# A change to a kernel

A Trainium2 kernel in raw Bass. Each change is traced through the code before it is run; then its result is given, and at the end why.

## The inputs

From the reference program:

~~~python
kernel_name = 'mk_xattn_ffn_d4_seqx_r4_9c0a28'
~~~

The reference program's inputs, by name, type and shape:

~~~text
x: float32 [2, 1024, 256]
ctx_512: float32 [2, 77, 128]
L0_xattn_Wq: float32 [256, 256]
L0_xattn_bq: float32 [256]
L0_xattn_Wk: float32 [128, 256]
L0_xattn_bk: float32 [256]
L0_xattn_Wv: float32 [128, 256]
L0_xattn_bv: float32 [256]
L0_xattn_Wo: float32 [256, 256]
L0_xattn_bo: float32 [256]
L0_ffn_router_indices: int32 [512, 2]
L0_ffn_routing_weights: float32 [512, 8]
L0_ffn_gate_up_proj: float32 [8, 256, 512]
L0_ffn_gate_up_proj_bias: float32 [8, 512]
L0_ffn_down_proj: float32 [8, 256, 256]
L0_ffn_down_proj_bias: float32 [8, 256]
L1_xattn_ln1_g: float32 [256]
L1_xattn_ln1_b: float32 [256]
L1_xattn_ln2_g: float32 [256]
L1_xattn_ln2_b: float32 [256]
L1_xattn_a1_wq: float32 [16, 256, 32]
L1_xattn_a1_wk: float32 [16, 256, 32]
L1_xattn_a1_wv: float32 [16, 256, 32]
L1_xattn_a1_li1_w: float32 [512, 256]
L1_xattn_a1_li1_b: float32 [256]
L1_xattn_a1_lnx_g: float32 [256]
L1_xattn_a1_lnx_b: float32 [256]
L1_xattn_a1_lny_g: float32 [256]
L1_xattn_a1_lny_b: float32 [256]
L1_xattn_a1_ln3_g: float32 [256]
L1_xattn_a1_ln3_b: float32 [256]
L1_xattn_a1_li2_w: float32 [256, 1024]
L1_xattn_a1_li2_b: float32 [1024]
L1_xattn_a1_li3_w: float32 [1024, 256]
L1_xattn_a1_li3_b: float32 [256]
L1_xattn_a2_wq: float32 [16, 256, 32]
L1_xattn_a2_wk: float32 [16, 128, 32]
L1_xattn_a2_wv: float32 [16, 128, 32]
L1_xattn_a2_li1_w: float32 [512, 256]
L1_xattn_a2_li1_b: float32 [256]
L1_xattn_a2_lnx_g: float32 [256]
L1_xattn_a2_lnx_b: float32 [256]
L1_xattn_a2_lny_g: float32 [128]
L1_xattn_a2_lny_b: float32 [128]
L1_xattn_a2_ln3_g: float32 [256]
L1_xattn_a2_ln3_b: float32 [256]
L1_xattn_a2_li2_w: float32 [256, 1024]
L1_xattn_a2_li2_b: float32 [1024]
L1_xattn_a2_li3_w: float32 [1024, 256]
L1_xattn_a2_li3_b: float32 [256]
L1_ffn_w_g: float32 [256, 8]
L1_ffn_c_fc: float32 [8, 256, 1024]
L1_ffn_c_proj: float32 [8, 1024, 256]
L2_xattn_Wq: float32 [256, 256]
L2_xattn_Wkv: float32 [512, 128]
L2_xattn_Wo: float32 [256, 256]
L2_ffn_wqkv: float32 [2, 256, 1536]
L2_ffn_q_scale: float32 [2, 64]
L2_ffn_k_scale: float32 [2, 64]
L2_ffn_wo: float32 [2, 512, 256]
L2_ffn_ln_g: float32 [2, 256]
L2_ffn_ln_b: float32 [2, 256]
L2_ffn_w1: float32 [2, 256, 1364]
L2_ffn_b1: float32 [2, 1364]
L2_ffn_w2: float32 [2, 682, 256]
L2_ffn_b2: float32 [2, 256]
L3_xattn_Wq: float32 [256, 256]
L3_xattn_bq: float32 [256]
L3_xattn_Wk: float32 [128, 256]
L3_xattn_bk: float32 [256]
L3_xattn_Wv: float32 [128, 256]
L3_xattn_bv: float32 [256]
L3_ffn_wg: float32 [256, 8]
L3_ffn_w1: float32 [8, 256, 1024]
L3_ffn_b1: float32 [8, 1024]
L3_ffn_w2: float32 [8, 1024, 256]
L3_ffn_b2: float32 [8, 256]
~~~

## The kernel

This version passes the check below. Parts that the changes do not touch are left out, as marked.

~~~python
from contextlib import ExitStack, contextmanager
import numpy as np
import concourse.bass as bass
from concourse import mybir
F32 = mybir.dt.float32
F32R = mybir.dt.float32r
BF16 = mybir.dt.bfloat16
I32 = mybir.dt.int32
U32 = mybir.dt.uint32
ALU = mybir.AluOpType
ACT = mybir.ActivationFunctionType
AX = mybir.AxisListType
P = 128
# ... lines 14 to 18 left out
D = 256
KD = D // P
# ... lines 21 to 30 left out
def after(n):
    return n + START
# ... lines 33 to 35 left out
def stage(nc, *names):
    with ExitStack() as held:
        sems = [held.enter_context(nc.semaphore(n)) for n in names]
        if sems:
            with nc.Block() as opening:
                @opening.sync
                def _(sp):
                    for s in sems:
                        sp.sem_clear(s)
                        sp.sem_inc(s, START)
        with nc.Block() as block:
            yield (block, *sems)
# ... lines 48 to 58 left out
def build_constants(nc, k, cols_dram, ctx_dram, x_dram):
    with stage(nc, "x_loaded", "vectors_loaded", "ctx_loaded", "pool_step", "ctx_turned", "ctx_copied", "ones_set") as (
# ... lines 61 to 113 left out
def row_norms(dve, step, src, norm, first, n):
# ... lines 115 to 117 left out
    before = step.n
    for u in range(n):
        ins = dve.bn_stats(stats[:, :, u], src[:, first + u, :])
# ... lines 121 to 126 left out
    step(dve.tensor_scalar(var, var, 1.0 / src.shape[2], EPS, ALU.mult, ALU.add))
# ... lines 128 to 135 left out
def normalise_group(dve, g, xn, src, norm, turned, normed):
    for u in range(GT):
# ... lines 138 to 140 left out
        if norm is None:
            dve.tensor_copy(xn[:, u, :], src[:, t, :]).then_inc(normed, 1)
        else:
            dve.tensor_scalar(xn[:, u, :], src[:, t, :], mean_of(norm, t), rstd_of(norm, t),
                              ALU.subtract, ALU.mult).then_inc(normed, 1)
def first_group(dve, norm_step, xn, src, norm, turned, normed, meanwhile=None):
    step = Chain(dve, norm_step)
    row_norms(dve, step, src, norm, 0, GT)
    normalise_group(dve, 0, xn, src, norm, turned, normed)
    if meanwhile is not None:
        meanwhile()
    row_norms(dve, step, src, norm, GT, T - GT)
# ... lines 153 to 165 left out
def copy_group(act, g, xT, psT, gains, turned, copied, xT_read, reads):
    for q in range(2):
# ... lines 168 to 171 left out
        for dst, gain in zip(xT, gains):
            out = dst[:, :, q * 2 * P:(q + 1) * 2 * P].rearrange("p c (u n) -> p c u n", n=P)
            if gain is None:
                act.activation(out, turned_pair, ACT.Copy).then_inc(copied, 1)
# ... lines 176 to 180 left out
def low_part(eng, low, whole, high):
    return eng.tensor_tensor(low, whole, high.bitcast(F32), ALU.subtract)
# ... lines 183 to 187 left out
def ffn(nc, k, src, acc, w1, w2, gain, b1, b2row, glu=False):
    F = w2.shape[0]
    blocks = [(f, min(P, F - f)) for f in range(0, F, P)]
    NB = len(blocks)
# ... lines 192 to 194 left out
    with ExitStack() as held:
        sb = tiles(nc, held)
        w1s, w1h, w1l = (sb(n, [P, KD, w1.shape[1]], t) for n, t in (("w1s", F32), ("w1h", F32R), ("w1l", F32R)))
        w2s, w2h, w2l = (sb(n, [P, NB, D], t) for n, t in (("w2s", F32), ("w2h", F32R), ("w2l", F32R)))
# ... lines 199 to 212 left out
        with stage(nc, "w1_loaded", "w2_loaded", "w_high", "w1_split", "w2_split", "normed", "turned", "copied", "x_high", "x_split",
                   "h_ready", "h_done", "h_high", "h_split", "gate_done", "y_ready", "y_added", "norm_step",
                   "bias_added") as (
                block, w1_loaded, w2_loaded, w_high, w1_split, w2_split, normed, turned, copied, x_high, x_split,
                h_ready, h_done, h_high, h_split, gate_done, y_ready, y_added, norm_step, bias_added):
            @block.sync
            def _(sp):
                sp.dma_start(w1s[:, :, :], w1.rearrange("(c p) f -> p c f", p=P)).then_inc(w1_loaded, 16)
                sp.dma_start(w2s[:, 0:full, :],
                             w2[0:full * P, :].rearrange("(c p) f -> p c f", p=P)).then_inc(w2_loaded, 16)
                if rest:
                    sp.dma_start(w2s[0:rest, full, :], w2[full * P:F, :]).then_inc(w2_loaded, 16)
# ... lines 225 to 227 left out
            def _(pe):
                def first_layer(out, j, f, m, at):
# ... lines 230 to 232 left out
                    mm.then_inc(h_ready, 1)
# ... lines 234 to 243 left out
                def output(g):
                    pe.wait_ge(w2_split, after(NW - 1))
                    pe.wait_ge(h_split, after((g + 1) * NB))
                    for u in range(GT):
# ... lines 248 to 252 left out
                        mm.then_inc(y_ready, 1)
# ... lines 254 to 262 left out
            def _(act):
                hidden = 2 * NB if glu else NB
                def body(g, last):
                    for j, (f, m) in enumerate(blocks):
                        if not glu:
                            act.wait_ge(h_ready, after(g * NB + (j + 1)))
# ... lines 269 to 271 left out
                        else:
                            act.wait_ge(h_ready, after(g * 2 * NB + (2 * j + 1)))
# ... lines 274 to 276 left out
                    if not last:
                        copy_group(act, g + 1, [xT], psT, [gain], turned, copied, h_ready, hidden)
                act.wait_ge(w1_loaded, after(16))
                act.activation(w1h[:, :, :], w1s[:, :, :], ACT.Copy).then_inc(w_high, 1)
                copy_group(act, 0, [xT], psT, [gain], turned, copied, h_ready, hidden)
                act.wait_ge(w2_loaded, after(w2_all))
                for p, c in w2_places:
                    act.activation(w2h[p, c, :], w2s[p, c, :], ACT.Copy).then_inc(w_high, 1)
                each_group(act, body)
            @block.vector
            def _(dve):
                def split_x(g):
# ... lines 289 to 291 left out
                    low_part(dve, xl[:, :, :], xT[:, :, :], xh[:, :, :]).then_inc(x_split, 1)
                def split_h(g, j, m):
# ... lines 294 to 296 left out
                    low_part(dve, hl[0:m, j, :], hw[0:m, j % RING, :], hh[0:m, j, :]).then_inc(h_split, 1)
                def body(g, last):
                    if not last:
                        normalise_group(dve, g + 1, xn, src, norm, turned, normed)
                    dve.wait_ge(y_ready, after(g * GT))
                    for j, (f, m) in enumerate(blocks):
                        if glu:
                            dve.wait_ge(h_ready, after(g * 2 * NB + (2 * j + 2)))
# ... lines 305 to 312 left out
                    for u in range(GT):
                        t = g * GT + u
                        dve.wait_ge(bias_added, after(T))
                        dve.wait_ge(y_ready, after(g * GT + (u + 1)))
                        dve.tensor_tensor(acc[:, t, :], psY[u % 2], acc[:, t, :], ALU.add).then_inc(y_added, 1)
                def split_w1():
                    dve.wait_ge(w_high, after(1))
                    low_part(dve, w1l[:, :, :], w1s[:, :, :], w1h[:, :, :]).then_inc(w1_split, 1)
                    split_x(0)
                first_group(dve, norm_step, xn, src, norm, turned, normed, split_w1)
                each_group(dve, body)
            @block.gpsimd
            def _(pool):
                for n, (p, c) in enumerate(w2_places):
                    pool.wait_ge(w_high, after(n + 2))
                    low_part(pool, w2l[p, c, :], w2s[p, c, :], w2h[p, c, :]).then_inc(w2_split, 1)
                with pool.Fori(0, T) as t:
                    if acc is src:
                        pool.wait_ge(normed, after(t + 1))
                    pool.tensor_tensor(acc[:, t, :], acc[:, t, :], b2s[:, :], ALU.add).then_inc(bias_added, 1)
def project(nc, k, src, gains, turned_jobs, row_jobs, loads):
    with ExitStack() as held:
        sb = tiles(nc, held)
# ... lines 336 to 345 left out
        with stage(nc, "w_loaded", "normed", "turned", "copied", "feat_ready", "feat_out", "row_ready", "row_out",
                   "norm_step") as (
                block, w_loaded, normed, turned, copied, feat_ready, feat_out, row_ready, row_out, norm_step):
            @block.sync
            def _(sp):
                for dst, weights in loads:
                    sp.dma_start(dst, weights).then_inc(w_loaded, 16)
            @block.tensor
            def _(pe):
# ... lines 355 to 371 left out
                pe.wait_ge(w_loaded, after(16 * len(loads)))
                each_group(pe, body)
            @block.scalar
            def _(act):
                last_read, n = (row_ready, NR) if NR else (feat_ready, NF)
                def body(g, last):
                    for j, (w, a, dst, u, f) in enumerate(rows):
                        act.wait_ge(row_ready, after(g * NR + (j + 1)))
                        act.activation(dst[:, 4 * f:4 * f + 4, bass.ds(g * GT + u, 1), :].rearrange("p a t n -> p (a t) n"),
                                       k.ps[:, 5 + j % RING, :].rearrange("p (a n) -> p a n", a=4),
                                       ACT.Copy).then_inc(row_out, 1)
# ... lines 383 to 387 left out
            def _(dve):
                def body(g, last):
                    if not last:
                        normalise_group(dve, g + 1, xn, src, norm, turned, normed)
# ... lines 392 to 396 left out
                first_group(dve, norm_step, xn, src, norm, turned, normed)
# ... lines 398 to 408 left out
def cross_attention(nc, k, d, srcT, QT, O, wk, wv, bk, bvrow, scale):
# ... lines 410 to 413 left out
    with ExitStack() as held:
        sb = tiles(nc, held)
# ... lines 416 to 418 left out
        with ExitStack() as prep:
# ... lines 420 to 424 left out
            with stage(nc, "wk_loaded", "wv_loaded", "zeroed", "rep_made", "k_ready", "k_out", "v_ready", "v_out") as (
# ... lines 426 to 504 left out
        with stage(nc, "pads_zeroed", "q_staged", "s_ready", "shifted", "exp_done", "pt_ready", "pt_copied",
# ... lines 506 to 561 left out
            def _(act):
# ... lines 563 to 567 left out
                def copy_pt(it, c):
                    act.wait_ge(pt_ready, after(it * IT + (c + 1)))
                    act.wait_ge(o_ready, after(it * IT + (c - 1)))
                    act.activation(pT[:, c % 2, :, :].rearrange("p a n -> p (a n)"),
                                   psPT.rearrange("p a n -> p (a n)")[:, 0:5 * P], ACT.Copy).then_inc(pt_copied, 1)
# ... lines 573 to 612 left out
def out_project(nc, k, O, w, brow, add_to, also=None):
    NB = w.shape[0] // P
    with ExitStack() as held:
        sb = tiles(nc, held)
# ... lines 617 to 620 left out
        with stage(nc, "w_loaded", "o_staged", "turned", "copied", "y_ready", "y_added", "summed") as (
                block, w_loaded, o_staged, turned, copied, y_ready, y_added, summed):
            @block.sync
            def _(sp):
                sp.dma_start(ws[:, :, :], w.rearrange("(c p) f -> p c f", p=P)).then_inc(w_loaded, 16)
                if brow is not None:
                    sp.dma_start(bs[:, :], brow).then_inc(w_loaded, 16)
# ... lines 628 to 636 left out
            def _(pe):
                pe.wait_ge(w_loaded, after(32 if brow is not None else 16))
                with pe.Fori(0, T // 2) as i:
# ... lines 640 to 645 left out
                    for u in range(2):
# ... lines 647 to 653 left out
                        mm.then_inc(y_ready, 1)
            @block.scalar
            def _(act):
                with act.Fori(0, T // 2) as i:
                    act.wait_ge(y_ready, after(2 * i))
                    for u in range(2):
                        act.wait_ge(turned, after(2 * i + (u + 1)))
                        act.activation(OT[:, u, :], k.ps[:, u, 0:NB * P], ACT.Copy).then_inc(copied, 1)
            @block.vector
            def _(dve):
                with dve.Fori(0, T // 2) as i:
                    for u in range(2):
                        t = 2 * i + u
                        dve.wait_ge(y_ready, after(2 * i + (u + 1)))
# ... lines 668 to 676 left out
def normalise_context(nc, k, gain, yT):
    with ExitStack() as held:
        sb = tiles(nc, held)
        norm = sb("norm", [P, 11, BATCH])
        cn = sb("cn", [P, BATCH, IMG])
        with stage(nc, "norm_step", "normed", "turned") as (block, norm_step, normed, turned):
# ... lines 683 to 702 left out
def cross_layer(nc, k, d, src, add_to, also, wq, bq, wk, bk, wv, bvrow, wo, borow, gain, ctxT):
    W = 16 * d
    with ExitStack() as outer:
        O = tiles(nc, outer)("O", [P, W // P, T, P])
        with ExitStack() as held:
            sb = tiles(nc, held)
            QT = sb("QT", [P, W // P, TOK])
            with ExitStack() as front:
                wqs = tiles(nc, front)("wqs", [P, KD, W])
                project(nc, k, src, [gain], [(wqs, 0, QT, bq, 1.0)], [],
# ... lines 713 to 724 left out
def self_attention(nc, k, QT, KT, V):
    QB = TB
    NB = BATCH * (16 // HG)
# ... lines 728 to 730 left out
    UNITS = [(h, q) for h in range(HG) for q in range(QB)]
    NU = len(UNITS)
# ... lines 733 to 736 left out
    with ExitStack() as held:
        sb = tiles(nc, held)
# ... lines 739 to 745 left out
        with stage(nc, "split_done", "even_stacked", "odd_stacked", "s_ready", "max_done", "exp_done", "masked",
# ... lines 747 to 751 left out
            def _(sp):
# ... lines 753 to 761 left out
                with sp.Fori(0, NB - 1) as it:
                    for h in range(2, HG + 2):
                        sp.wait_ge(max_done, after(it * NU + QB * (h - 1)))
                        stack(it, h)
                for h in range(2, HG):
                    sp.wait_ge(s_ready, after((NB - 1) * NU + QB * (h - 1)))
                    stack(NB - 1, h)
            @block.gpsimd
            def _(pool):
                with pool.Fori(0, NB) as it:
                    for n, (h, q) in enumerate(UNITS):
                        pool.wait_ge(exp_done, after(it * NU + (n + 1)))
# ... lines 774 to 776 left out
            def _(pe):
                def scores(it, n):
                    h, q = UNITS[n % NU]
                    if q == 0:
                        pe.wait_ge(stacked[h % 2], after(LOAD * 2 * it + LOAD * (n // QB // 2 + 1)))
                    pe.wait_ge(exp_done, after(it * NU + (n - 1)))
# ... lines 783 to 786 left out
                def turn(it, n):
                    q = UNITS[n][1]
                    pe.wait_ge(masked, after(it * NU + (n + 1)))
                    pe.wait_ge(near_copied, after(it * NU + n))
# ... lines 791 to 800 left out
                def values(it, n):
                    h, q = UNITS[n]
                    pe.wait_ge(near_copied, after(it * NU + (n + 1)))
                    if q < HALF:
                        pe.wait_ge(far_copied, after(it * NW + wide_before(n + 1)))
                    pe.wait_ge(o_done, after(it * NU + (n - 1)))
# ... lines 807 to 810 left out
                def units(it, last):
                    for n in range(NU):
                        if n + 2 < NU or not last:
# ... lines 814 to 817 left out
                    values(it, NU - 1)
# ... lines 819 to 824 left out
            def _(act):
                def exps(it, n):
                    act.wait_ge(max_done, after(it * NU + (n + 1)))
                    act.wait_ge(o_done, after(it * NU + (n - 3)))
# ... lines 829 to 831 left out
                def copy_near(it, n):
                    near = min(HALF, QB - UNITS[n][1]) * P
                    act.wait_ge(o_ready, after(it * NU + (n - 1)))
                    act.wait_ge(near_turned, after(it * NU + (n + 1)))
                    act.activation(pT[:, n % 2, 0:near], k.ps[:, 4, 0:near], ACT.Copy).then_inc(near_copied, 1)
                def units(it, last):
                    for n in range(NU):
                        if n + 1 < NU or not last:
# ... lines 840 to 846 left out
            def _(dve):
                def split(it):
                    for j, src in ((0, QT), (2, KT)):
                        dve.tensor_scalar(parts[:, j, :].bitcast(I32), src[:, bass.ds(it * SEQ, SEQ)].bitcast(I32),
                                          HIGH_PART, None, ALU.bitwise_and).then_inc(split_done, 1)
                    dve.wait_ge(split_done, after(4 * it + 2))
                    for j, src in ((1, QT), (3, KT)):
                        dve.tensor_tensor(parts[:, j, :], src[:, bass.ds(it * SEQ, SEQ)], parts[:, j - 1, :],
                                          ALU.subtract).then_inc(split_done, 1)
                def maxima(it, n):
                    dve.wait_ge(s_ready, after(it * NU + (n + 1)))
                    dve.tensor_reduce(neg[:, n % 2:n % 2 + 1], k.ps[:, 2 * (n % 2):2 * (n % 2) + 2, :], AX.XY,
                                      ALU.max, negate=True).then_inc(max_done, 1)
                def copy_far(it, n):
                    near, far = HALF * P, (HALF - UNITS[n][1]) * P
                    dve.wait_ge(o_ready, after(it * NU + (n - 1)))
                    dve.wait_ge(far_turned, after(it * NW + wide_before(n + 1)))
                    dve.tensor_copy(pT[:, n % 2, near:near + far], k.ps[:, 5, 0:far]).then_inc(far_copied, 1)
                def normal(it, n):
                    h, q = UNITS[n]
                    dve.wait_ge(o_ready, after(it * NU + (n + 1)))
                    dve.reciprocal(inv[:, n % 2:n % 2 + 1], rs[:, n % 4:n % 4 + 1]).then_inc(inverse_done, 1)
                    dve.wait_ge(inverse_done, after(it * NU + (n + 1)))
                    dve.tensor_scalar(QT[:, bass.ds((it * QB + q) * P + h * SH, SH)], k.ps[:, 6 + n % 2, 0:SH],
                                      inv[:, n % 2:n % 2 + 1], None, ALU.mult).then_inc(o_done, 1)
                def units(it, last):
                    for n in range(NU):
                        if n == NU - QB - HALF and not last:
# ... lines 875 to 877 left out
                        if n + 2 < NU or not last:
# ... lines 879 to 883 left out
                    normal(it, NU - 1)
# ... lines 885 to 890 left out
def layer1_attention(nc, k, a):
    with ExitStack() as held:
        sb = tiles(nc, held)
# ... lines 894 to 898 left out
        with ExitStack() as outer:
            QT = tiles(nc, outer)("QT", [P, 4, TOK])
            with ExitStack() as inner:
                sb2 = tiles(nc, inner)
                KT, V = sb2("KT", [P, 4, TOK]), sb2("V", [P, 4, T, P])
                with ExitStack() as front:
                    sb3 = tiles(nc, front)
                    ws = [sb3(f"w{n}", [P, KD, 512]) for n in "qkv"]
                    project(nc, k, y,
                            [(k.col(A + "lnx_g"), k.col(A + "lnx_b")), (k.col(A + "lny_g"), k.col(A + "lny_b"))],
                            [(ws[0], 0, QT, None, float(SH) ** -0.5), (ws[1], 1, KT, None, 1.0)], [(ws[2], 1, V)],
                            [(w[:, :, :], turned_weights(a[A + n])) for w, n in zip(ws, ("wq", "wk", "wv"))])
# ... lines 911 to 924 left out
def add_rows(nc, k, rows):
    with stage(nc) as (block,):
# ... lines 927 to 929 left out
def layer_norm_rows(nc, k, src, dst, gain, a=None, keep=None):
    with ExitStack() as held:
        sb = tiles(nc, held)
# ... lines 933 to 935 left out
        with stage(nc, "gain_loaded", "norm_step", "scaled", "src_kept") as (
                block, gain_loaded, norm_step, scaled, src_kept):
            @block.sync
            def _(sp):
                if keep is not None:
                    sp.dma_start(keep, src[:, :, :].rearrange("p t d -> p (t d)")).then_inc(src_kept, 16)
# ... lines 942 to 947 left out
            def _(dve):
                step = Chain(dve, norm_step)
                row_norms(dve, step, src, norm, 0, T)
                if gain is not None:
                    dve.wait_ge(gain_loaded, after(32))
                for g in range(G):
                    for u in range(GT):
                        t = g * GT + u
                        if gain is None:
                            dve.tensor_scalar(dst[:, t, :], src[:, t, :], mean_of(norm, t), rstd_of(norm, t),
                                              ALU.subtract, ALU.mult)
                        else:
                            ins = dve.scalar_tensor_tensor(out=part[:, u, :], in0=src[:, t, :], scalar=mean_of(norm, t),
# ... lines 961 to 969 left out
def layer3_attention(nc, k, a):
    with ExitStack() as held:
        sb = tiles(nc, held)
# ... lines 973 to 975 left out
        with ExitStack() as front:
# ... lines 977 to 980 left out
            with stage(nc, "wk_loaded", "wv_loaded", "k_ready", "v_ready") as (
# ... lines 982 to 1013 left out
        with stage(nc, "q_staged", "s_ready", "max_done", "exp_done", "pt_ready", "pt_copied", "o_ready",
# ... lines 1015 to 1044 left out
            def _(act):
                with act.Fori(0, T // 2) as i:
# ... lines 1047 to 1051 left out
                    for u in range(2):
                        act.wait_ge(pt_ready, after(2 * i + (u + 1)))
                        act.activation(pT[0:CTX, u, :], k.ps[0:CTX, 2 + u, 0:P], ACT.Copy).then_inc(pt_copied, 1)
# ... lines 1055 to 1071 left out
def shift_rows(nc, k, x, h):
    H = D // 2
    with stage(nc, "zeroed", "moved", "copied") as (block, zeroed, moved, copied):
# ... lines 1075 to 1086 left out
def local_qkv(nc, k, a, layer, h, ws, bb, ab, QT, KT, V):
    with ExitStack() as held:
        sb = tiles(nc, held)
# ... lines 1090 to 1093 left out
        with stage(nc, "tables_loaded", "scaled") as (block, tables_loaded, scaled):
# ... lines 1095 to 1122 left out
        with stage(nc, "w_loaded", "normed", "turned", "copied", "qk_ready", "qk_out", "v_ready", "v_out", "squared",
                   "products", "summed", "ss_ready", "root_ready", "chain", "rotated", "qkt_ready", "qkt_out") as (
                block, w_loaded, normed, turned, copied, qk_ready, qk_out, v_ready, v_out, squared,
                products, summed, ss_ready, root_ready, chain, rotated, qkt_ready, qkt_out):
            @block.sync
            def _(sp):
                sp.dma_start(ws[:, :, :], turned_weights(a["L2_ffn_wqkv"][layer])).then_inc(w_loaded, 16)
# ... lines 1130 to 1142 left out
            def _(pe):
                def group(g):
                    turn_group(pe, g, k, xn, psT, normed, turned, copied, 1)
                    pe.wait_ge(w_loaded, after(16))
# ... lines 1147 to 1169 left out
            def _(act):
# ... lines 1171 to 1175 left out
                def tile(g, u):
                    act.wait_ge(qk_ready, after(g * GT + (u + 1)))
                    act.wait_ge(products, after(g * GT + (u - 1)))
                    act.activation(qk[:, u % 2, :, :], k.ps[:, 2 + 2 * (u % 2):4 + 2 * (u % 2), :],
                                   ACT.Copy).then_inc(qk_out, 1)
# ... lines 1181 to 1187 left out
                    act.activation(V[:, :, bass.ds(g * GT + u + 1, 1), :].rearrange("p a t n -> p (a t) n"),
                                   k.ps[:, 6, :].rearrange("p (a n) -> p a n", a=4), ACT.Copy).then_inc(v_out, 1)
                def copy_qk(g, u):
                    if isinstance(g, int) and (g, u) == (G - 1, GT - 2):
                        roots(G - 1, GT - 1)
                    for j, dst in enumerate((QT, KT)):
                        act.wait_ge(qkt_ready, after(g * 2 * GT + (2 * u + j + 1)))
                        at = (g * GT + u + 1) * P
                        act.activation(dst[:, :, bass.ds(at, P)], k.ps[:, 7, :].rearrange("p (c n) -> p c n", c=4),
                                       ACT.Copy).then_inc(qkt_out, 1)
# ... lines 1198 to 1246 left out
def local_attention(nc, k, QT, KT, V, O):
    HB = P // LD
    with ExitStack() as held:
        sb = tiles(nc, held)
# ... lines 1251 to 1256 left out
        with stage(nc, "pool_step") as (block, pool_step):
# ... lines 1258 to 1272 left out
        with stage(nc, "q_staged", "s_ready", "max_done", "exp_done", "near_turned", "near_copied", "far_turned",
# ... lines 1274 to 1335 left out
            def _(act):
# ... lines 1337 to 1345 left out
                def copy_near(i, c):
                    act.wait_ge(near_turned, after(i * N4 + (c + 1)))
                    act.wait_ge(o_ready, after(i * N4 + (c - 1)))
                    act.activation(pT[:, c % 2, 0:4, :].rearrange("p a n -> p (a n)"), k.ps[:, 4, :],
                                   ACT.Copy).then_inc(near_copied, 1)
# ... lines 1351 to 1390 left out
def layer2_ffn(nc, k, a):
    with ExitStack() as held:
# ... lines 1393 to 1395 left out
        for layer in range(2):
            with ExitStack() as outer:
                O = tiles(nc, outer)("O", [P, 4, T, P])
                with ExitStack() as inner:
# ... lines 1400 to 1408 left out
                    with stage(nc, "zeroed") as (block, zeroed):
# ... lines 1410 to 1422 left out
        with stage(nc, "x_back") as (block, x_back):
# ... lines 1424 to 1429 left out
def layer0_ffn(nc, k, a):
    NT = 4
    NF = 2
    with ExitStack() as held:
        sb = tiles(nc, held)
# ... lines 1435 to 1449 left out
        with stage(nc, "loaded", "normed", "turned", "copied", "h_ready", "picked", "weights_turned",
                   "weights_copied", "y_ready", "norm_step") as (
                block, loaded, normed, turned, copied, h_ready, picked, weights_turned, weights_copied, y_ready,
# ... lines 1453 to 1462 left out
            def _(dve):
# ... lines 1464 to 1476 left out
                for t in range(NT):
                    dve.wait_ge(y_ready, after(t + 1))
                    dve.tensor_tensor(k.x[:, t, :], k.x[:, t, :], k.ps[:, 3 + t, 0:D], ALU.add)
            @block.tensor
            def _(pe):
# ... lines 1482 to 1488 left out
                for t in range(NT):
                    pe.matmul(k.ps[:, 3 + t, 0:D], weightT[:, t, :], bd[:, :], start=True, stop=True).then_inc(y_ready, 1)
            @block.scalar
            def _(act):
                copy_group(act, 0, [xT], psT, [None], turned, copied, h_ready, 1)
        with stage(nc, "first_loaded", "second_loaded", "h_ready", "h_read", "gate_ready", "up_ready", "sig_ready",
                   "prod_ready", "inter_done", "y_ready", "y_added") as (
                block, first_loaded, second_loaded, h_ready, h_read, gate_ready, up_ready, sig_ready,
                prod_ready, inter_done, y_ready, y_added):
            w_loaded = (first_loaded, second_loaded)
            @block.sync
            def _(sp):
                with sp.Fori(0, E // 2) as i:
                    for e in range(2):
                        sp.wait_ge(y_ready, after(2 * NT * i))
                        sp.dma_start(gu[e][:, :, :], a["L0_ffn_gate_up_proj"][bass.ds(2 * i + e, 1)].rearrange(
                            "e (c p) f -> p (e c) f", p=P)).then_inc(w_loaded[e], 16)
                        sp.dma_start(dn[e][:, :, :], a["L0_ffn_down_proj"][bass.ds(2 * i + e, 1)].rearrange(
                            "e (c p) f -> p (e c) f", p=P)).then_inc(w_loaded[e], 16)
            @block.tensor
            def _(pe):
                def hidden(i, e):
                    pe.wait_ge(w_loaded[e], after(32 * (i + 1)))
                    for f in range(NF):
# ... lines 1513 to 1518 left out
                        mm.then_inc(h_ready, 1)
                def down(i, e):
                    pe.wait_ge(inter_done, after(2 * NF * i + NF * (e + 1)))
                    for t in range(NT):
# ... lines 1523 to 1526 left out
                        mm.then_inc(y_ready, 1)
# ... lines 1528 to 1533 left out
            def _(dve):
                def gates(i, e):
                    dve.wait_ge(inter_done, after(2 * NF * i + NF * e))
                    for f in range(NF):
                        n = 2 * NF * i + NF * e + f
                        col = lambda half: bias_cols[:, bass.ds((2 * i + e) * 4 + NF * half + f, 1)]
                        dve.wait_ge(h_ready, after(n + 1))
# ... lines 1541 to 1551 left out
                with dve.Fori(0, E // 2) as i:
                    gates(i, 0)
                    gates(i, 1)
                    for e in range(2):
                        for t in range(NT):
                            dve.wait_ge(y_ready, after(2 * NT * i + (NT * e + t + 1)))
# ... lines 1558 to 1576 left out
def route(nc, k, rows, wg, cap, top, slots, gather_at, scatter_at, weights):
    with ExitStack() as held:
        sb = tiles(nc, held)
# ... lines 1580 to 1583 left out
        with stage(nc, "w_loaded", "normed", "turned", "copied", "logits_ready") as (
                block, w_loaded, normed, turned, copied, logits_ready):
            @block.sync
            def _(sp):
                sp.dma_start(wgs[:, :, :], turned_weights(wg)).then_inc(w_loaded, 16)
# ... lines 1589 to 1597 left out
            def _(pe):
                pe.wait_ge(w_loaded, after(16))
# ... lines 1600 to 1622 left out
        with stage(nc, "dve_step", "exp_asked", "exp_done", "chosen", "ranked", "spare_made") as (
# ... lines 1624 to 1629 left out
            def _(dve):
                step = Chain(dve, dve_step)
                def first_best(values, j):
                    step(dve.tensor_reduce(best[:, j, :], values, AX.X, ALU.max))
                    step(dve.tensor_tensor(cand[:, :, :], values, wide(best[:, j, :]), ALU.is_equal))
                    step(dve.tensor_tensor(cand[:, :, :], cand[:, :, :], experts(e8[:, :]), ALU.mult))
                    step(dve.tensor_reduce(first[:, j, :], cand[:, :, :], AX.X, ALU.min))
                    step(dve.tensor_tensor(oh[:, j], experts(e8[:, :]), wide(first[:, j, :]), ALU.is_equal))
                step(dve.tensor_scalar(e8[:, :], k.eidx[:, :], -8.0, None, ALU.add))
                step(dve.tensor_copy(flat(lg[:, :, :]), k.ps[:, 2, 0:T * E]))
                if top == 2:
                    first_best(lg[:, :, :], 0)
                    step(dve.scalar_tensor_tensor(out=less[:, :, :], in0=oh[:, 0], scalar=NEG, in1=lg[:, :, :],
                                                  op0=ALU.mult, op1=ALU.add))
                    first_best(less[:, :, :], 1)
                    dve.tensor_tensor(dif[:, :], best[:, 1, :], best[:, 0, :], ALU.subtract).then_inc(exp_asked, 1)
                    step(dve.tensor_reduce(total[:, :], oh[:, 0].rearrange("p t e -> p e t"), AX.X, ALU.add))
                    dve.tensor_copy(all_total[:, :, :], experts(total[:, :])).then_inc(chosen, 1)
                    dve.wait_ge(exp_done, after(1))
                    step(dve.tensor_scalar(den[:, :], gate[:, 1, :], 1.0, None, ALU.add))
                    step(dve.reciprocal(gate[:, 0, :], den[:, :]))
                    step(dve.tensor_tensor(gate[:, 1, :], gate[:, 1, :], gate[:, 0, :], ALU.mult))
                else:
                    step(dve.tensor_reduce(best[:, 0, :], lg[:, :, :], AX.X, ALU.max))
                    dve.tensor_tensor(lg[:, :, :], lg[:, :, :], wide(best[:, 0, :]), ALU.subtract).then_inc(exp_asked, 1)
                    dve.wait_ge(exp_done, after(1))
                    step(dve.tensor_reduce(den[:, :], less[:, :, :], AX.X, ALU.add))
                    step(dve.reciprocal(dif[:, :], den[:, :]))
                    step(dve.tensor_tensor(less[:, :, :], less[:, :, :], wide(dif[:, :]), ALU.mult))
                    first_best(less[:, :, :], 0)
                    step(dve.tensor_copy(gate[:, 0, :], best[:, 0, :]))
                    dve.tensor_copy(den[:, :], best[:, 0, :]).then_inc(chosen, 1)
                dve.wait_ge(spare_made, after(1))
                for j in range(top):
                    dve.wait_ge(ranked, after(j + 1))
                    step(dve.tensor_tensor(flat(cand[:, :, :]), k.ps[:, 3 + j, 0:T * E], flat(oh[:, j]), ALU.mult))
                    step(dve.tensor_reduce(rank[:, :], cand[:, :, :], AX.X, ALU.add))
                    step(dve.tensor_scalar(keep[:, :], rank[:, :], float(cap), None, ALU.is_lt))
                    step(dve.tensor_tensor(weights[:, j, :], gate[:, j, :], keep[:, :], ALU.mult))
                    step(dve.tensor_scalar(slot[:, :], first[:, j, :], 8.0, float(cap), ALU.add, ALU.mult))
                    step(dve.tensor_tensor(slot[:, :], slot[:, :], rank[:, :], ALU.add))
                    step(dve.tensor_tensor(slot[:, :], slot[:, :], keep[:, :], ALU.mult))
                    step(dve.tensor_copy(gather_at[:, j, :], slot[:, :]))
                    step(dve.tensor_scalar(keep[:, :], keep[:, :], -1.0, 1.0, ALU.mult, ALU.add))
                    step(dve.tensor_tensor(keep[:, :], keep[:, :], spare[:, j, :], ALU.mult))
                    step(dve.tensor_tensor(slot[:, :], slot[:, :], keep[:, :], ALU.add))
                    step(dve.tensor_copy(scatter_at[:, j, :], slot[:, :]))
            @block.scalar
            def _(act):
                act.wait_ge(exp_asked, after(1))
                if top == 2:
                    act.activation(gate[:, 1, :], dif[:, :], ACT.Exp).then_inc(exp_done, 1)
                else:
                    act.activation(less[:, :, :], lg[:, :, :], ACT.Exp).then_inc(exp_done, 1)
            @block.tensor
            def _(pe):
                pe.wait_ge(chosen, after(1))
                for j in range(top):
                    mine = flat(oh[:, j])
                    out = k.ps[:, 3 + j, :]
                    pe.matmul(out[:, 0:T * E], k.upper[:, :], mine, start=True, stop=False)
                    if j:
                        pe.matmul(out[:, 0:T * E], k.ones[:, :], flat(all_total[:, :, :]), start=False, stop=False)
                    for s in range(1, T):
                        mm = pe.matmul(out[:, s * E:T * E], k.ones[:, :], mine[:, 0:(T - s) * E], start=False,
                                       stop=(s == T - 1))
                    mm.then_inc(ranked, 1)
def run_experts(nc, k, sent, made, w1, w2, cap, b1, b2):
    NU = cap // P
    parts = 1 if cap <= 512 else 2
    CN = cap // parts
    NB = w2.shape[1] // P
    HN = parts * NB
    BANKS, RING = 3, 4
    pairs = [(u, min(2, NU - u)) for u in range(0, NU, 2)]
    NPR = len(pairs)
    W = NB * P // 2
    pieces = [(0, c, slice(m * W, (m + 1) * W)) for c in range(KD) for m in range(2)]
    W1P = len(pieces)
    pieces += [(1, slice(j, j + 2), slice(0, D)) for j in range(0, NB, 2)]
# ... lines 1710 to 1716 stand in the diff
        b2s = [sb(f"b2s{e}", [P, D]) for e in range(2)] if b2 is not None else None
        xT, xh, xl = (sb(n, [P, KD, cap], t) for n, t in (("xT", F32), ("xh", F32R), ("xl", F32R)))
# ... lines 1719 to 1729 stand in the diff
                    for e in range(2):
                        body(i, e, 2 * i + e, False)
                for e in range(2):
                    body(E // 2 - 1, e, E - 2 + e, e == 1)
            @block.sync
            def _(sp):
# ... lines 1736 to 1744 stand in the diff
                def store(n, e):
                    sp.wait_ge(y_copied, after(NU * (n + 1)))
                    sp.dma_start(made[bass.ds(n * cap, cap), :].rearrange("(p u) d -> p u d", u=NU),
                                 ys[e][:, :, :]).then_inc(stored, 16)
# ... lines 1749 to 1760 stand in the diff
                for e in range(2):
                    store(E - 2 + e, e)
                sp.wait_ge(stored, after(16 * E))
            @block.tensor
            def _(pe):
                def turn(n, e):
                    for j, (u, m) in enumerate(pairs):
                        pe.wait_ge(copied, after(NPR * n + slot_free(j, NPR, 2)))
                        for v in range(m):
                            for c in range(KD):
                                mm = pe.transpose(k.ps[:, j % 2, (c * m + v) * P:(c * m + v + 1) * P],
                                                  xs[e][:, u + v, c * P:(c + 1) * P], k.ident[:, :])
                        mm.then_inc(turned, 1)
                def body(i, e, n, last):
                    pe.wait_ge(w_low, after(NP * n + W1P))
                    pe.wait_ge(x_split, after(n + 1))
                    for m in range(HN):
                        at, j = m // NB * CN, m % NB
                        pe.wait_ge(h_done, after(HN * n + slot_free(m, HN, BANKS)))
                        for c in range(KD):
                            b = slice(j * P, (j + 1) * P)
                            mm = product(pe, k.ps[:, 2 + m % BANKS, 0:CN], (high[e][0][:, c, b], low[e][0][:, c, b]),
                                         (xh[:, c, at:at + CN], xl[:, c, at:at + CN]),
                                         start=(c == 0), stop=(c == KD - 1))
                        mm.then_inc(h_ready, 1)
                    if not last:
                        pe.wait_ge(x_loaded[1 - e], after(16 * (i + 1 + e)))
                        turn(n + 1, 1 - e)
                    pe.wait_ge(w_low, after(NP * (n + 1)))
                    pe.wait_ge(h_split, after(HN * (n + 1)))
                    for u in range(NU):
                        pe.wait_ge(y_copied, after(NU * n + slot_free(u, NU, 3)))
                        for j in range(NB):
                            b = slice(u * P, (u + 1) * P)
                            mm = product(pe, k.ps[:, 5 + u % 3, 0:D], (hh[:, j, b], hl[:, j, b]),
                                         (high[e][1][:, j, :], low[e][1][:, j, :]), start=(j == 0), stop=(j == NB - 1))
                        mm.then_inc(y_ready, 1)
                pe.wait_ge(x_loaded[0], after(16))
                turn(0, 0)
                each_expert(pe, body)
            @block.scalar
# ... lines 1802 to 1808 stand in the diff
                        act.wait_ge(h_ready, after(HN * n + (m + 1)))
                        act.wait_ge(h_split, after(HN * n + (m - RING + 1)))
                        bias = 0.0 if b1 is None else b1[:, bass.ds(n * NB + j, 1)]
                        act.activation(hw[:, m % RING, :], k.ps[:, 2 + m % BANKS, 0:CN],
# ... lines 1813 to 1822 stand in the diff
            @block.gpsimd
            def _(pool):
# ... lines 1825 to 1831 stand in the diff
            def _(dve):
                def split_x(n):
                    for j, (u, m) in enumerate(pairs):
                        dve.wait_ge(turned, after(NPR * n + (j + 1)))
                        if j == 0:
                            dve.wait_ge(h_ready, after(HN * n))
                        dve.tensor_copy(xT[:, :, u * P:(u + m) * P], k.ps[:, j % 2, 0:KD * m * P].rearrange(
                            "p (c n) -> p c n", c=KD)).then_inc(copied, 1)
                    dve.wait_ge(copied, after(NPR * (n + 1)))
                    dve.tensor_copy(xh[:, :, :], xT[:, :, :]).then_inc(x_high, 1)
                    dve.wait_ge(x_high, after(n + 1))
                    low_part(dve, xl[:, :, :], xT[:, :, :], xh[:, :, :]).then_inc(x_split, 1)
                def body(i, e, n, last):
                    dve.wait_ge(y_ready, after(NU * n))
                    for m in range(HN):
                        at, j = m // NB * CN, m % NB
                        h, whole = hh[:, j, at:at + CN], hw[:, m % RING, :]
                        dve.wait_ge(h_done, after(HN * n + (m + 1)))
                        dve.tensor_copy(h, whole).then_inc(h_high, 1)
                        dve.wait_ge(h_high, after(HN * n + (m + 1)))
                        low_part(dve, hl[:, j, at:at + CN], whole, h).then_inc(h_split, 1)
                    if not last:
                        split_x(n + 1)
                    dve.wait_ge(stored, after(16 * 2 * i))
                    if b2 is not None:
                        dve.wait_ge(b_loaded[e], after(16 * (i + 1)))
                    for u in range(NU):
                        dve.wait_ge(y_ready, after(NU * n + (u + 1)))
                        psY = k.ps[:, 5 + u % 3, 0:D]
                        if b2 is None:
                            dve.tensor_copy(ys[e][:, u, :], psY).then_inc(y_copied, 1)
                        else:
                            dve.tensor_tensor(ys[e][:, u, :], psY, b2s[e][:, :], ALU.add).then_inc(y_copied, 1)
                split_x(0)
                each_expert(dve, body)
def mixture(nc, k, wg, w1, w2, cap, top, b1=None, b2=None):
    slots = E * cap
    ID = nc.next_id()
    sent = nc.dram_tensor(f"sent_{ID}", (slots + top * TOK, D), F32).ap()
    made = nc.dram_tensor(f"made_{ID}", (slots, D), F32).ap()
    rows_sent, *rows_fetched = k.mixture_sems[top]
    with ExitStack() as held:
        sb = tiles(nc, held)
        gather_at, scatter_at = (sb(n, [P, top, T], U32) for n in ("gather_at", "scatter_at"))
        weights = sb("weights", [P, top, T])
        with ExitStack() as inner:
            sb2 = tiles(nc, inner)
            rows = sb2("rows", [P, T, D])
            zeros = sb2("zeros", [P, 2048])
            layer_norm_rows(nc, k, k.x, rows, None)
            with stage(nc, "zeroed", "filled") as (block, zeroed, filled):
                @block.vector
                def _(dve):
                    dve.memset(zeros[:, :], 0.0).then_inc(zeroed, 1)
                @block.sync
                def _(sp):
                    n = slots * D // P // 2048
                    sp.wait_ge(zeroed, after(1))
                    for j in range(n):
                        sp.dma_start(sent[0:slots, :].rearrange("(p r) d -> p (r d)", p=P)[:, j * 2048:(j + 1) * 2048],
                                     zeros[:, :]).then_inc(filled, 16)
                    sp.wait_ge(filled, after(16 * n))
            route(nc, k, rows, wg, cap, top, slots, gather_at, scatter_at, weights)
            with stage(nc) as (block,):
                @block.gpsimd
                def _(pool):
                    for j in range(top):
                        for t in range(T):
                            pool.indirect_dma_start(
                                sent, bass.IndirectOffsetOnAxis(ap=scatter_at[:, j, t:t + 1], axis=0),
                                rows[:, t, :], None).then_inc(rows_sent, 16)
                    pool.wait_ge(rows_sent, 16 * top * T)
        run_experts(nc, k, sent, made, w1, w2, cap, b1, b2)
        back = sb("back", [P, top, T, D])
        with stage(nc, "added") as (block, added):
            @block.gpsimd
            def _(pool):
                for t in range(T):
                    for j in range(top):
                        pool.indirect_dma_start(
# ... lines 1912 to 1927 left out
def layer1_ffn(nc, k, a):
    w1, w2 = a["L1_ffn_c_fc"], a["L1_ffn_c_proj"]
    cap = 2 * TOK * 5 // 4 // E
    cap += cap % 2
    mixture(nc, k, a["L1_ffn_w_g"], w1, w2, cap, 2)
# ... lines 1933 to 1943 left out
def build(nc, a, out, layers=range(8)):
    ncols = sum(n for _, n in COLUMNS)
    with ExitStack() as held:
        sb = tiles(nc, held)
# ... lines 1948 to 1974 left out
        with stage(nc, "stored") as (block, stored):
# ... lines 1976 to 2005 left out
    of = dict(a)
# ... lines 2007 to 2029 left out
~~~

## The check

Each version is built for the chip and then run in the instruction-level simulator with its race detector on. The run must end, and the outputs must be finite and agree with the reference within bounds. A version can fail by a data race, a semaphore race, a deadlock, NaN or inf, wrong values, a read of memory that it has not written, or a refusal by the build. The simulator fills memory that was never written with NaN and refuses most reads of bytes that still belong to an earlier tile. The race detector takes semaphore waits and drains, with what follows from them, as order. Queue order serves between TensorE's matmuls and transposes, except in the row-tile case below; on another engine it does not order a compute instruction's write after an earlier compute instruction's read, whatever the distance. It also counts as data races, when nothing orders them, two engines on one PSUM bank and 32-partition quadrant, reads included; two matmuls from different row tiles of one tiling mode into one bank and quadrant; and two Pool instructions in which different Q7 cores both read or both write the same 16 partitions, the cores being counted from each operand's start partition. A wait on an engine's compute instruction covers its earlier compute instructions. Most reads of SBUF or PSUM bytes last written under another tensor's name are refused, padding included.

## Change 1, to the kernel above

~~~diff
--- before.py
+++ after.py
@@ -1710,7 +1710,7 @@
     NP = len(pieces)
     with ExitStack() as held:
         sb = tiles(nc, held)
-        raw = (sb("w1s", [P, KD, NB * P]), sb("w2s", [P, NB, D]))
+        raw = [(sb(f"w1s{e}", [P, KD, NB * P]), sb(f"w2s{e}", [P, NB, D])) for e in range(2)]
         high = [(sb(f"w1h{e}", [P, KD, NB * P], F32R), sb(f"w2h{e}", [P, NB, D], F32R)) for e in range(2)]
         low = [(sb(f"w1l{e}", [P, KD, NB * P], F32R), sb(f"w2l{e}", [P, NB, D], F32R)) for e in range(2)]
         xs = [sb(f"xs{e}", [P, NU, D]) for e in range(2)]
@@ -1719,11 +1719,12 @@
         hw = sb("hw", [P, RING, CN])
         hh, hl = sb("hh", [P, NB, cap], F32R), sb("hl", [P, NB, cap], F32R)
         ys = [sb(f"ys{e}", [P, NU, D]) for e in range(2)]
-        with stage(nc, "w_loaded", "even_x_loaded", "odd_x_loaded", "even_b_loaded", "odd_b_loaded", "w_high", "w_low",
+        with stage(nc, "even_w_loaded", "odd_w_loaded", "even_x_loaded", "odd_x_loaded", "even_b_loaded", "odd_b_loaded", "w_high", "w_low",
                    "turned", "copied", "x_high", "x_split", "h_ready", "h_done", "h_high", "h_split", "y_ready",
                    "y_copied", "stored") as (
-                block, w_loaded, even_x_loaded, odd_x_loaded, even_b_loaded, odd_b_loaded, w_high, w_low,
+                block, even_w_loaded, odd_w_loaded, even_x_loaded, odd_x_loaded, even_b_loaded, odd_b_loaded, w_high, w_low,
                 turned, copied, x_high, x_split, h_ready, h_done, h_high, h_split, y_ready, y_copied, stored):
+            w_loaded = (even_w_loaded, odd_w_loaded)
             x_loaded, b_loaded = (even_x_loaded, odd_x_loaded), (even_b_loaded, odd_b_loaded)
             def each_expert(eng, body):
                 with eng.Fori(0, E // 2 - 1) as i:
@@ -1736,9 +1737,9 @@
                 def load(n, e):
                     sp.dma_start(xs[e][:, :, :], sent[bass.ds(n * cap, cap), :].rearrange(
                         "(p u) d -> p u d", u=NU)).then_inc(x_loaded[e], 16)
-                    for w, src in zip(raw, (w1, w2)):
+                    for w, src in zip(raw[e], (w1, w2)):
                         sp.dma_start(w[:, :, :], src[bass.ds(n, 1)].rearrange("e (c p) f -> p (e c) f", p=P)
-                                     ).then_inc(w_loaded, 16)
+                                     ).then_inc(w_loaded[e], 16)
                 def load_bias(n, e):
                     if b2 is not None:
                         sp.dma_start(b2s[e][:, :], b2[bass.ds(n, 1), :].to_broadcast([P, D])).then_inc(b_loaded[e], 16)
@@ -1749,12 +1750,11 @@
                 load(0, 0)
                 load_bias(0, 0)
                 load_bias(1, 1)
-                sp.wait_ge(w_low, after(NP))
                 load(1, 1)
                 with sp.Fori(0, E // 2 - 1) as i:
                     for e in range(2):
                         n = 2 * i + e
-                        sp.wait_ge(w_low, after(NP * (n + 2)))
+                        sp.wait_ge(h_ready, after(HN * n + 1))
                         load(n + 2, e)
                         store(n, e)
                         load_bias(n + 2, e)
@@ -1802,7 +1802,7 @@
             def _(act):
                 def high_piece(q, e):
                     w, a, b = pieces[q]
-                    act.activation(high[e][w][:, a, b], raw[w][:, a, b], ACT.Copy).then_inc(w_high, 1)
+                    act.activation(high[e][w][:, a, b], raw[e][w][:, a, b], ACT.Copy).then_inc(w_high, 1)
                 def body(i, e, n, last):
                     for m in range(HN):
                         j = m % NB
@@ -1813,10 +1813,10 @@
                                        ACT.Gelu if b1 is None else ACT.Relu, bias=bias).then_inc(h_done, 1)
                         if m < NP and not last:
                             if m == 0:
-                                act.wait_ge(w_loaded, after(32 * (n + 2)))
+                                act.wait_ge(w_loaded[1 - e], after(32 * (i + 1 + e)))
                                 act.wait_ge(y_ready, after(NU * n))
                             high_piece(m, 1 - e)
-                act.wait_ge(w_loaded, after(32))
+                act.wait_ge(w_loaded[0], after(32))
                 for q in range(NP):
                     high_piece(q, 0)
                 each_expert(act, body)
@@ -1825,7 +1825,7 @@
                 def low_pieces(n, e):
                     for q, (w, a, b) in enumerate(pieces):
                         pool.wait_ge(w_high, after(NP * n + (q + 1)))
-                        low_part(pool, low[e][w][:, a, b], raw[w][:, a, b], high[e][w][:, a, b]).then_inc(w_low, 1)
+                        low_part(pool, low[e][w][:, a, b], raw[e][w][:, a, b], high[e][w][:, a, b]).then_inc(w_low, 1)
                 low_pieces(0, 0)
                 each_expert(pool, lambda i, e, n, last: None if last else low_pieces(n + 1, 1 - e))
             @block.vector
~~~

### Trace

1. The hunks, in the diff's order.
 - `raw` becomes a list of two pairs, `w1s0/w2s0` and `w1s1/w2s1`, F32, replacing one pair.
 - `w_loaded` becomes `even_w_loaded` and `odd_w_loaded`, joined in a tuple indexed by expert parity.
 - `load(n, e)` writes `raw[e]` and increments `w_loaded[e]`.
 - SP: the wait `w_low, after(NP)` before `load(1, 1)` goes. In the loop `w_low, after(NP * (n + 2))` becomes `h_ready, after(HN * n + 1)`.
 - ACT: `high_piece` reads `raw[e][w]`. The waits become `w_loaded[1 - e], after(32 * (i + 1 + e))` and `w_loaded[0], after(32)`.
 - Pool: `low_part` reads `raw[e][w]`.

2. Names and producers. Does each reader get bytes written under its own name? `load(0, 0)` writes `w1s0` and `w2s0`; `load(1, 1)` writes `w1s1` and `w2s1`. ACT's first pieces read `raw[0]` after `act.wait_ge(w_loaded[0], after(32))`. In body n, ACT reads `raw[1 - e]`, which is the parity of n+1. Pool calls `low_pieces(n + 1, 1 - e)`, the same parity, behind `w_high`. Indexing closes. Shapes and dtypes are those of the old operands.

3. Counts on the split semaphores. Each load adds 32 to one parity.
 - i=0, e=0: ACT needs expert 1, the first odd load. The wait is 32*(0+1+0) = 32, right.
 - i=0, e=1: ACT needs expert 2, the second even load. The wait is 32*(0+1+1) = 64, right.
 - i=3, e=0 and e=1: expert 7, fourth odd load, 128; expert 8, fifth even load, 160. Both right.
 - At the end, the body with `E // 2 - 1` and e=0 asks for the last odd load, 32*(E//2), which equals all odd increments. With e=1 `last` is true and nothing is awaited.

4. Can increments of a later load fill an earlier wait? The Trainium skill warns that two DMAs in flight on one semaphore can do so. The two DMAs of one load are both awaited by the full 32. The next load of that parity, n+2, follows the first `h_ready` of body n. That matmul follows `pe.wait_ge(w_low, after(NP * n + W1P))`, whose pieces follow ACT's high pieces, which follow ACT's wait on load n. So the earlier wait is met before the later increment. No semaphore race here.

5. `xs[e]` under the earlier wait. `load(n + 2, e)` overwrites `xs[e]`, read by `turn(n, e)`. For n=0, `turn(0, 0)` precedes body 0 on PE. For other n it stands in body n-1. The matmul that posts `h_ready` number HN*n+1 comes later on PE than all those transposes, and a wait on it covers PE's earlier instructions. This closes by `mm.then_inc(h_ready, 1)`.

6. `w1s` under the earlier wait. The readers of `raw[e][0]` for expert n are pieces 0 to W1P-1, since `pieces` lists w1 first and `W1P = len(pieces)` is taken before the w2 pieces are added. With KD=2 and two halves, W1P=4. PE waits for `w_low` at NP*n+4 before any matmul of body n. Those four Pool subtractions are complete, and each followed its ACT piece through `w_high`. The w1 half closes.

7. `w2s` under the earlier wait. Does `h_ready` number HN*n+1 also follow the readers of `raw[e][1]`? Those readers are pieces 4 to NP-1. Take n=0:
 - ACT runs `for q in range(NP): high_piece(q, 0)`, pieces 4 and up reading `w2s0`.
 - Pool runs `low_pieces(0, 0)`, pieces 4 and up reading `w2s0` after `w_high`.
 - PE enters body 0 once `w_low` is START+4 and `x_split` is START+1. After the first pair of c products it posts `h_ready` START+1.
 - SP wakes on `sp.wait_ge(h_ready, after(1))` and issues `load(2, 0)`, whose third DMA writes all of `w2s0`.
 Nothing in that chain includes `w_low` START+5 or beyond.

8. Is there another path that would cover them? PE waits for the rest only at `pe.wait_ge(w_low, after(NP * (n + 1)))`, after all HN hidden blocks and thus after the first `h_ready`. `x_split` for expert 0 comes from DVE, whose `split_x(0)` waits on `turned`, `copied` and `x_high`, none of which come from Pool or from ACT's weight pieces. The left-over `h_done` wait at m=0, through `slot_free`, can only refer to earlier hidden blocks, of which there are none for expert 0. SP itself has waited only on load-side matters before this point; `store(0, 0)` comes after `load(n + 2, e)`. Some SP lines around 1749 are left in the diff or untouched, and `load_bias(0, 0)`/`load_bias(1, 1)` add no wait on Pool. Pool finishing piece 3 says nothing of piece 4, which follows it on the queue. So Pool's read of `w2s0` and the DMA's write are unordered, and for n=0 ACT's read of pieces 4 and up is unordered too.

9. A later trip, n=2 (i=1, e=0). SP waits for `h_ready` at 2*HN+1. PE's relevant wait is `w_low` at 2*NP+4. Earlier PE waits reach only 2*NP, the end of expert 1. SP's `store(1, 1)` covers expert 1's outputs, which again needed only 2*NP. Pool's pieces 4 to NP-1 of expert 2 read `w2s0` while `load(4, 0)` may write it. DVE and ACT chains never wait on `w_low`. The hole repeats on every loop trip; it is not a start effect.

10. The old wait `w_low, after(NP * (n + 2))` held every piece of expert n+1 and earlier, so it covered w2 as well. The new one drops that cover for the w2 half. In time the x and w1 DMAs go ahead of the w2 DMA, which may well keep the values right. For these two accesses the detector, however, counts only waits and drains, with what follows from them, as order, so distance in time does not help.

11. Deadlock and space. The first load pair now has no wait; later loads wait on PE body n, which needs only load n, already issued. No cycle appears. Space: one extra pair is `KD*NB*P*4 + NB*D*4` bytes per partition, 2 KiB per 128 columns of hidden width. The outer tiles are left out, so the total cannot be formed and a refusal by the allocator stays a small possibility.

12. Weighing. The certain fault is the unordered overwrite of `w2s0` by `load(2, 0)` against Pool's w2 low pieces (and ACT's high pieces for expert 0), first met at i=0, e=0. It holds on every schedule as a missing order. Allocation is the only thing that could come earlier, and nothing printed shows it failing. The forecast is a data race on SBUF.

Verdict before the run: it fails with a data race (chance of passing: 4 in 100).

### Result

The version failed with a data race.

~~~text
RaceCondition: Single-core race (core 0)
WRITE(w2s0_10978) without proper synchronization with prior op READ(w2s0_10978) which is Pool instruction #465, but this WRITE is only synchronized with Pool instructions through #464. The current op is SDMA packets on HWDGE queue of SP (qSPDynamicHW) engines 0,1,2,3,4,5,6,7,8,9,10,11,12,13,14,15 (#318 on engine 0).
Prior Instruction I-12677 :  PL TensorTensor wait:S[w_high]>=13 out=[dt.float32r@w2l0_10986_set:[[2048, 128], [1, 512]]] in=[dt.float32@w2s0_10978_set:[[2048, 128], [1, 512]], dt.float32@w2h0_10982_set:[[2048, 128], [1, 512]]] op=AluOpType.subtract  update:S[w_low]++1
Current Instruction I-11087 :  SP DMACopy out=[dt.float32@w2s0_10978_set:[[2048, 128], [256, 8], [1, 256]], R64[SP_bcreg0_lo:SP_bcreg0_hi]] in=[dt.float32@in_L1_ffn_c_proj_set:R[SP_tmp_11084][[256, 128], [32768, 8], [1, 256]], R64[SP_bcreg0_lo:SP_bcreg0_hi]] queue=qSPDynamicHW mode=Copy oob_is_err=True cce_op=AluOpType.bypass single_packet=False ant_dge_precooked=True  update:S[even_w_loaded]+=16
~~~

## Trying a fix

Step 7 already found this. The message's WRITE is the `w2s0` DMA of `load(2, 0)`. Pool #465, waiting `w_high` >= 13, writes a 512-wide slice of `w2l0`: piece 4, with #464 piece 3. SP must also wait for all NP pieces of expert n, while `h_ready` stays for `xs[e]`.

~~~diff
--- before.py
+++ after.py
@@ -1756,4 +1756,5 @@
                         n = 2 * i + e
                         sp.wait_ge(h_ready, after(HN * n + 1))
+                        sp.wait_ge(w_low, after(NP * (n + 1)))
                         load(n + 2, e)
                         store(n, e)
~~~

`w_low` at NP * (n + 1) covers every Pool read of `raw[e]` for expert n, and through `w_high` every ACT read; `h_ready` still covers the transposes of `xs[e]`. Those pieces need only load n, already issued, so no cycle of waits appears. Each parity's next increments still follow ACT's wait on load n. The failed run was already simulated, so space is settled. A hidden race in a left-out line is the remaining risk, and a small one. Chance of passing: 94 in 100.

The patched version passed the check.

The run confirms that the added `w_low` wait removes the reported race, and the check found no second fault; the patched version was not run on a chip. It cures the fault. It orders a little more than the fault needs, since the `xs` and w1 DMAs, already covered by `h_ready`, now wait for the w2 pieces too. The forecast's "need only load n" is false: ACT's pieces also wait for `h_ready` and `y_ready`, but of earlier bodies, so no cycle follows.

## Why change 1 failed

The deciding rule is the check's: between a Pool read and a later DMA write, only waits and drains, with what follows from them, give order. Before the change, `sp.wait_ge(w_low, after(NP * (n + 2)))` protected both weight buffers. A chip can be harmed too: the Trainium skill says a DMA is held only by the issuing sequencer's wait, so late Pool pieces could read expert n+2's weights and subtract expert n's high part from them (not run).

The trace in hindsight. The forecast was right, and steps 7 and 9 decided it. One false remark is in step 8, "SP itself has waited only on load-side matters before this point": the printed SP code has no wait at all before the first `h_ready` wait, and the conclusion stands. Step 8's remark on `slot_free` rested on left-out lines, and step 10's "may well keep the values right" is a guess. Step 3's item on expert 8, with its count of 160, does not fit the printed `route`, whose offset of -8.0 suits eight experts; with eight, i=3 and e=1 is the last body and awaits no load. Step 11's "needs only load n" is false as well: body n also follows the earlier bodies, with their loads and stores, but SP has issued all of those before, so there is still no cycle. The run reached the simulator, which settles step 11's doubt about space. ACT's unordered reads of expert 0's w2 pieces are likely real, though the message does not name them; the patched version orders them by `w_high` and `w_low`.

To carry over. When a wait before a buffer reload is moved to an earlier consumer signal, check for each buffer the load overwrites that this signal, or another wait before the load, follows all its readers; a signal gated on the first part of the pieces does not cover the rest.
